# A change to a kernel

A Trainium2 kernel in raw Bass. Each change is traced through the code before it is run; then its result is given, and at the end why.

## The inputs

From the reference program:

~~~python
kernel_name = 'mk_decoder_postln_d1_seqx_r8_9449c5'
~~~

The reference program's inputs, by name, type and shape:

~~~text
x: float32 [32, 64, 128]
ctx_1024: float32 [32, 64, 128]
mask_BxS2_bf1: bool [32, 64]
L0_attn_beta: float32 [16]
L0_attn_Wq: float32 [128, 128]
L0_attn_bq: float32 [128]
L0_attn_Wk: float32 [128, 128]
L0_attn_bk: float32 [128]
L0_attn_Wv: float32 [128, 128]
L0_attn_bv: float32 [128]
L0_attn_Wo: float32 [128, 128]
L0_attn_bo: float32 [128]
L0_xattn_W_q: float32 [128, 128]
L0_xattn_W_kv: float32 [128, 256]
L0_xattn_W_c: float32 [128, 128]
L0_ffn_w_gate: float32 [128, 8]
L0_ffn_c_fc: float32 [8, 128, 384]
L0_ffn_c_proj: float32 [8, 192, 128]
~~~

## The kernel

This version passes the check below. Parts that the changes do not touch are left out, as marked.

~~~python
from contextlib import ExitStack
import numpy as np
import concourse.bass as bass
from concourse import mybir
ALU = mybir.AluOpType
ACT = mybir.ActivationFunctionType
AX = mybir.AxisListType
F32 = mybir.dt.float32
BF16 = mybir.dt.bfloat16
U32 = mybir.dt.uint32
U8 = mybir.dt.uint8
S, B, C = 32, 64, 128
N = S * B
H, D = 16, 8
T = 128
NT = N // T
CT = 4
CH = CT * T
NC = N // CH
G = 4
I = H // G
V9 = D + 1
E, K2, CAP = 8, 2, 512
F = 192
FR = F - 128
ROW = C + 2
RB = 8
EPS = 1e-5
POOL_HEADS, ACT_HEADS, DMA_HEADS = range(0, 8), range(8, 12), range(12, H)
YS = 6
PAIR = [i ^ 1 for i in range(32)]
UNUSED = 1e6
K_ID, K_TRI, K_CAUSAL = 0, 128, 256
K_COSQ, K_SINQ, K_COSK, K_SINK = 288, 352, 416, 480
K_RANK, K_BASE, K_COEF, K_HEAD = 544, 552, 560, 564
K_COLS = K_HEAD + H
# ... lines 37 to 65 left out
def decoder_layer(nc, xT_d, ctxT_d, mask_d, cols_d, bv_d, w1_d, w2_d, wg_d, fc_d, proj_d, const_d, dest_d, blank_d, out):
    with ExitStack() as ctx:
        def sb(name, shape, dt=F32):
            return ctx.enter_context(nc.sbuf_tensor(name, shape, dt))
        def sem(name):
            return ctx.enter_context(nc.semaphore(name))
        slots_d = nc.dram_tensor("slots_d", (E * CAP, ROW), F32, kind="Internal").ap()
        picks_d = nc.dram_tensor("picks_d", (K2 * N, C), F32, kind="Internal").ap()
# ... lines 74 to 103 left out
        O = [sb(f"O{i}", [128, G, I, D]) for i in range(2)]
        OT = [sb(f"OT{i}", [128, T]) for i in range(2 * CT)]
# ... lines 106 to 112 left out
        xlin, ebuf, lbuf, wbuf = ([soft[:, 2 * n + i, :] for i in range(2)] for n in range(4))
# ... lines 114 to 123 left out
        SC = [soft[:, 4 + 2 * i:6 + 2 * i, :].rearrange("p a (h b) -> p (a h) b", b=B) for i in range(2)]
        PT = [work[:, 2 * i:2 * i + 2, :].rearrange("p a (h k s) -> p (a h) k s", k=2, s=S) for i in range(2)]
# ... lines 126 to 147 left out
        Y = [wide[i][:, 0:4, :].rearrange("p a (t c) -> p (a t) c", c=C) for i in range(2)]
        Z = wide[0][:, 4:8, :].rearrange("p a (t c) -> p (a t) c", c=C)
        R = wide[1][:, 4:8, :].rearrange("p a (t c) -> p (a t) c", c=C)
        PS = [ctx.enter_context(nc.psum_tensor(f"PS{i}", [128, 512], F32)) for i in range(3)]
        PSS = [ctx.enter_context(nc.psum_tensor(f"PSS{i}", [128, 2, 512], F32)) for i in range(2)]
        PS7 = ctx.enter_context(nc.psum_tensor("PS7", [128, 512], F32))
        ld_x = [sem(f"ld_x{c}") for c in range(NC)]
        ld_w1, ld_cst, ld_cols, ld_bv = sem("ld_w1"), sem("ld_cst"), sem("ld_cols"), sem("ld_bv")
        ld_ctx, ld_w2, ld_mask, ld_dest = sem("ld_ctx"), sem("ld_w2"), sem("ld_mask"), sem("ld_dest")
        ld_wg, ld_fc, ld_pj, ld_blank = sem("ld_wg"), sem("ld_fc"), sem("ld_pj"), sem("ld_blank")
        z_wide = [sem(f"z_wide{i}") for i in range(2)]
        z_small, z_cos, z_vb, z_vb1 = sem("z_small"), sem("z_cos"), sem("z_vb"), sem("z_vb1")
        init_d = sem("init_d")
        widened = [sem(f"widened{i}") for i in range(2)]
        wide_pool, wide_act = sem("wide_pool"), sem("wide_act")
        w_ready, t_ready = sem("w_ready"), sem("t_ready")
        rope_cos, rope_sin = sem("rope_cos"), sem("rope_sin")
        act_chain, dve_chain, pool_chain = sem("act_chain"), sem("dve_chain"), sem("pool_chain")
        sc_ready, xb_ready = sem("sc_ready"), sem("xb_ready")
        tabs_ready, rows_ready, ones_ready = sem("tabs_ready"), sem("rows_ready"), sem("ones_ready")
        pe_qk, pe_v1, pe_s1, pe_pv, pe_out, pe_t1 = (sem(n) for n in ("pe_qk", "pe_v1", "pe_s1", "pe_pv", "pe_out", "pe_t1"))
        sp_abs, sp_lin, sp_exp, sp_ln, sp_done = (sem(n) for n in ("sp_abs", "sp_lin", "sp_exp", "sp_ln", "sp_done"))
        p1_ready, v1_ready = sem("p1_ready"), sem("v1_ready")
        o_norm, o_ready = sem("o_norm"), sem("o_ready")
        mv_ready, r0_ready, normed = sem("mv_ready"), sem("r0_ready"), sem("normed")
        x1T_ready = sem("x1T_ready")
        pe_rope, rope_mul, rope_done = sem("pe_rope"), sem("rope_mul"), sem("rope_done")
        pe_v2, v2_ready, pe_s2, sub_done, exp_done, pt_ready = (
            sem(n) for n in ("pe_v2", "v2_ready", "pe_s2", "sub_done", "exp_done", "pt_ready"))
        pe_t2, x2T_ready, pe_gate, gate_sub, gate_exp, mem_ready, pe_cum, slot_ready = (
            sem(n) for n in ("pe_t2", "x2T_ready", "pe_gate", "gate_sub", "gate_exp", "mem_ready", "pe_cum", "slot_ready"))
        scattered = sem("scattered")
        et_in = [sem(f"et_in{e}") for e in range(E)]
        pe_te, xeT_ready, pe_h, sil_ready, hid_ready, pe_y, ys_ready = (
# ... lines 182 to 188 left out
        ROPES = [(w, c) for c in range(NC) for w in "kq"]
        def out_psum(t):
            return (PSS[1][:, 0, :] if t < NT else PS[0])[:, (t % CT) * 128:(t % CT) * 128 + 128]
# ... lines 192 to 205 left out
        def widen_wait(eng, u):
            if u < NC:
                eng.wait_ge(sp_done, 2 * u + 1)
            else:
                eng.wait_ge(rope_done, ROPES.index(("k", u - NC)) + 1)
# ... lines 211 to 216 left out
        def widen_pool(pool, u):
            widen_wait(pool, u)
            for h in POOL_HEADS:
                ins = pool.tensor_scalar(wide[u % 2][:, h, :], narrow(u)[:, :], col(K_HEAD + h), 0.0, ALU.mult, ALU.add)
            ins.then_inc(wide_pool, 1)
        def widen_act(act, u):
            widen_wait(act, u)
            for h in ACT_HEADS:
                ins = act.activation(wide[u % 2][:, h, :], narrow(u)[:, :], ACT.Copy, scale=col(K_HEAD + h))
            ins.then_inc(wide_act, 1)
        def weigh(act, e):
            act.wait_ge(pe_y, e + 1)
            if e >= YS:
                act.wait_ge(picked[e - YS], 16 * CT)
            for j in range(CT):
                act.activation(ys[e % YS][:, j, :], PS7[:, j * C:(j + 1) * C], ACT.Copy,
                               scale=et[e][:, j, C + 1:C + 2]).then_inc(ys_ready, 1)
        def expert_psum(e):
            if e % 2:
                return PSS[1][:, 0, :], PSS[1][:, 1, :], PS[1][:, :]
            return PSS[0][:, 0, :], PSS[0][:, 1, :], PS[2][:, :]
        def rope_products(dve, n):
            w, c = ROPES[n]
            dve.wait_ge(pe_rope, n + 1)
            if n == 1:
                dve.wait_ge(tabs_ready, 2)
            if n >= 2:
                dve.wait_ge(rope_done, n - 1)
            if w == "k":
                cos = cst[:, None, K_COSK:K_COSK + B].to_broadcast([128, CH // B, B])
                sin = cst[:, None, K_SINK:K_SINK + B].to_broadcast([128, CH // B, B])
            else:
                cos, sin = (tab[:, c * CH:(c + 1) * CH].rearrange("p (s b) -> p s b", b=B) for tab in (cosq, sinq))
            v = lambda ap: ap[:, :].rearrange("p (s b) -> p s b", b=B)
            dve.stream_shuffle(rb[n % 2][:, :], PS[1][:, :], PAIR).then_inc(rope_cos, 1)
            dve.tensor_tensor(v(ra[n % 2]), v(PS[1]), cos, ALU.mult).then_inc(rope_mul, 1)
            dve.wait_ge(rope_cos, n + 1)
            dve.tensor_tensor(v(rb[n % 2]), v(rb[n % 2]), sin, ALU.mult).then_inc(rope_sin, 1)
        block = ctx.enter_context(nc.Block())
        @block.sync
        def _(sp):
            sp.dma_start(w1[:, :, :], w1_d.rearrange("p (a n) -> p a n", a=4)).then_inc(ld_w1, 16)
            for c in range(NC):
                sp.dma_start(xT[:, c * CH:(c + 1) * CH], xT_d[:, c * CH:(c + 1) * CH]).then_inc(ld_x[c], 16)
            sp.dma_start(ctxT[:, :], ctxT_d).then_inc(ld_ctx, 16)
            sp.dma_start(w2[:, :, :], w2_d.rearrange("p (a n) -> p a n", a=4)).then_inc(ld_w2, 16)
            def widen(u):
                widen_wait(sp, u)
                if u < 2:
                    sp.wait_ge(z_wide[u], 1)
                for h in DMA_HEADS:
                    sp.dma_start(wide[u % 2][D * h:D * h + D, h, :], narrow(u)[D * h:D * h + D, :]).then_inc(widened[u % 2], 16)
            for u in range(2 * NC):
                widen(u)
                if u == 0:
                    sp.dma_start(fc[:, :, :], fc_d.rearrange("p (e f) -> p e f", e=E)).then_inc(ld_fc, 16)
                    sp.dma_start(pj0[:, :, :], proj_d[:, 0:128, :].rearrange("e p n -> p e n")).then_inc(ld_pj, 16)
                    sp.wait_ge(z_small, 1)
                    sp.dma_start(pj1[64:128, :, :], proj_d[:, 128:F, :].rearrange("e p n -> p e n")).then_inc(ld_pj, 16)
                    sp.dma_start(wg[:, :], wg_d).then_inc(ld_wg, 16)
            sp.wait_ge(scattered, 16 * NT * K2)
            for e in range(E):
                sp.dma_start(et[e][:, :, :], slots_d[e * CAP:(e + 1) * CAP, :].rearrange("(p j) n -> p j n", j=CT)).then_inc(et_in[e], 16)
            for e in range(E):
                sp.wait_ge(picked[e], 16 * CT)
            for c in range(NC):
                for k in range(K2):
                    sp.dma_start(Y[k][:, c * CT:(c + 1) * CT, :],
                                 picks_d[k * N + c * CH:k * N + (c + 1) * CH, :].rearrange("(t p) n -> p t n", p=T)).then_inc(y_in[c], 16)
            out_v = out.rearrange("s b n -> (s b) n").rearrange("(t p) n -> p t n", p=T)
            for c in range(NC):
                sp.wait_ge(normed, 2 * NT + CT * (c + 1))
                sp.dma_start(out_v[:, c * CT:(c + 1) * CT, :], R[:, c * CT:(c + 1) * CT, :]).then_inc(stored, 16)
            sp.wait_ge(stored, 16 * NC)
        @block.gpsimd
        def _(pool):
            chain = [0]
            def link(ins):
                chain[0] += 1
                ins.then_inc(pool_chain, 1)
                pool.wait_ge(pool_chain, chain[0])
            first, last = DMA_HEADS[0], DMA_HEADS[-1] + 1
            pool.memset(wide[0][:, first:last, :], 0.0).then_inc(z_wide[0], 1)
            pool.memset(wide[1][:, first:last, :], 0.0).then_inc(z_wide[1], 1)
            pool.memset(pj1[:, :, :], 0.0).then_inc(z_small, 1)
            pool.memset(zero_sb[:, :], 0.0).then_inc(z_cos, 1)
            pool.wait_ge(ld_cst, 16)
            def softplus_rest(c):
                for r in range(2):
                    n = 2 * c + r
                    pool.wait_ge(sp_exp, n + 1)
                    if c:
                        pool.wait_ge(sp_done, n - 1)
                    pool.tensor_scalar(wbuf[r][:, :], ebuf[r][:, :], 1.0, -1.0, ALU.add, ALU.add).then_inc(w_ready, 1)
                    pool.wait_ge(w_ready, n + 1)
                    pool.tensor_tensor(wbuf[r][:, :], ebuf[r][:, :], wbuf[r][:, :], ALU.subtract).then_inc(t_ready, 1)
            softplus_rest(0)
            widen_pool(pool, 0)
            pool.wait_ge(ld_cols, 16)
            for c in range(NC):
                pool.wait_ge(ld_x[c], 16)
            pool.tensor_scalar(xb[:, :], xT[:, :], cols[:, 3:4], 1.0, ALU.add, ALU.mult).then_inc(xb_ready, 1)
            softplus_rest(1)
            widen_pool(pool, 1)
            pool.wait_ge(ld_mask, 16)
            link(pool.tensor_scalar(maskf[:, :], mask8[:, :], 1.0, 0.0, ALU.mult, ALU.add))
            pool.tensor_scalar(mrow[:, :], maskf[:, :], col(K_COEF), 0.0, ALU.mult, ALU.add).then_inc(rows_ready, 1)
            pool.tensor_scalar(nrow[:, :], maskf[:, :], col(K_COEF + 2), col(K_COEF + 1), ALU.mult, ALU.add).then_inc(rows_ready, 1)
            softplus_rest(2)
            widen_pool(pool, 2)
            pool.wait_ge(init_d, 16 * 2 * E)
            m3 = maskf[:, :].rearrange("p (s b) -> p s b", b=B)
            for tab, k in ((cosq, K_COSQ), (sinq, K_SINQ)):
                pool.tensor_tensor(tab[:, :].rearrange("p (s b) -> p s b", b=B), m3,
                                   cst[:, None, k:k + B].to_broadcast([128, S, B]), ALU.mult).then_inc(tabs_ready, 1)
            softplus_rest(3)
            widen_pool(pool, 3)
            def rope_sum(n):
# ... lines 335 to 342 left out
                dst = kT2[c % 2] if w == "k" else qT2[c % 2]
                pool.tensor_tensor(dst[:, :], ra[n % 2][:, :], rb[n % 2][:, :], ALU.add).then_inc(rope_done, 1)
            for n, (w, c) in enumerate(ROPES):
                rope_sum(n)
# ... lines 347 to 356 left out
            for c in range(NC):
                pool.wait_ge(y_in[c], 32)
                pool.tensor_tensor(Z[:, c * CT:(c + 1) * CT, :], Y[0][:, c * CT:(c + 1) * CT, :], Y[1][:, c * CT:(c + 1) * CT, :], ALU.add).then_inc(y_sum, 1)
        @block.scalar
        def _(act):
            chain = [0]
            def link(ins):
                chain[0] += 1
                ins.then_inc(act_chain, 1)
                act.wait_ge(act_chain, chain[0])
# ... lines 367 to 379 left out
            def softplus(c, r):
                n = 2 * c + r
                act.wait_ge(pe_qk, n + 1)
                if c:
                    act.wait_ge(sp_done, n - 1)
                act.activation(ebuf[r][:, :], PS[r][:, :], ACT.Abs, scale=scol[:, 0:1], bias=scol[:, 1 + r:2 + r]).then_inc(sp_abs, 1)
                act.activation(xlin[r][:, :], PS[r][:, :], ACT.Identity, scale=scol[:, 0:1], bias=scol[:, 1 + r:2 + r]).then_inc(sp_lin, 1)
                act.wait_ge(sp_abs, n + 1)
                act.activation(ebuf[r][:, :], ebuf[r][:, :], ACT.Exp, scale=-1.0).then_inc(sp_exp, 1)
                act.wait_ge(sp_exp, n + 1)
                act.activation(lbuf[r][:, :], ebuf[r][:, :], ACT.Ln, bias=1.0).then_inc(sp_ln, 1)
            def v1_copy(t):
                c, i = divmod(t, CT)
                act.wait_ge(pe_v1, c + 1)
                if t == 0:
                    act.wait_ge(z_vb1, 2)
                if t >= 2:
                    act.wait_ge(pe_pv, t - 1)
                for g in range(G):
                    ps = slice(32 * g, 32 * g + 32)
                    ins = act.copy(Vb1[t % 2][ps, :, g, 0:D], PS[2][ps, i * C:(i + 1) * C].rearrange("p (h d) -> p h d", d=D))
                ins.then_inc(v1_ready, 1)
            def norm_start(c):
                a, b = c * CT, (c + 1) * CT
                act.wait_ge(mv_ready, b)
                act.wait_ge(ld_cst, 16)
                link(act.activation(lnv[:, a:b], mv[:, a:b, 1], ACT.Ln, bias=col(K_COEF + 3)))
                act.activation(r0[:, a:b], lnv[:, a:b], ACT.Exp, scale=-0.5).then_inc(r0_ready, 1)
            def x1T_copy(c):
                act.wait_ge(pe_t1, CT * (c + 1))
                dst = x1T[:, :].rearrange("p (s b) -> p b s", b=B)[:, c * 4 * CT:(c + 1) * 4 * CT, :]
                act.copy(dst, PSS[1][:, 1, :].rearrange("p (b s) -> p b s", s=S)).then_inc(x1T_ready, 1)
            softplus(0, 0)
            softplus(0, 1)
            act.wait_ge(ld_cst, 16)
            widen_act(act, 0)
            act.wait_ge(ld_blank, 16)
            act.wait_ge(z_cos, 1)
            for k in range(NT + 8):
                if k < NT:
                    v1_copy(k)
                if k < CT:
                    for e in range(2 * k, 2 * k + 2):
                        rows = slice(e * CAP, (e + 1) * CAP)
                        act.dma_start(slots_d[rows, :].rearrange("(p j) n -> p (j n)", j=4), blank_sb[:, :]).then_inc(init_d, 16)
                        act.dma_start(picks_d[rows, :].rearrange("(p j) n -> p (j n)", j=4), zero_sb[:, :]).then_inc(init_d, 16)
                if k % CT == 0 and k // CT + 1 < NC:
                    softplus(k // CT + 1, 0)
                if k % CT == 1 and k // CT + 1 < NC:
                    softplus(k // CT + 1, 1)
                if k % CT == 2 and k // CT + 1 < NC:
                    widen_act(act, k // CT + 1)
                if k >= 5 and (k - 5) % CT == 0 and (k - 5) // CT < NC:
                    norm_start((k - 5) // CT)
                if k == NT + 1:
                    widen_act(act, NC)
                if k >= 7 and (k - 7) % CT == 0 and (k - 7) // CT < NC:
                    x1T_copy((k - 7) // CT)
            def v2_copy(t):
                c, i = divmod(t, CT)
                act.wait_ge(pe_v2, c + 1)
                if t == 0:
                    act.wait_ge(z_vb, 2)
                if t >= 2:
                    act.wait_ge(pe_pv, NT + t - 1)
                for g in range(G):
                    for k in range(2):
                        src = 32 * (2 * (g // 2) + k)
                        ins = act.copy(Vb2[t % 2][32 * g:32 * g + 32, k, :, g, 0:D],
                                       PS[2][src:src + 32, i * C:(i + 1) * C].rearrange("p (h d) -> p h d", d=D))
                ins.then_inc(v2_ready, 1)
            def exp2(t):
                act.wait_ge(sub_done, t + 1)
                act.activation(SC[t % 2][:, :, :], SC[t % 2][:, :, :], ACT.Exp).then_inc(exp_done, 1)
            def x2T_copy(c):
                act.wait_ge(pe_t2, c + 1)
                if c:
                    act.wait_ge(pe_gate, c)
                act.copy(x2T[:, :], PS[0][:, :]).then_inc(x2T_ready, 1)
            def gate_exp_step(c):
                act.wait_ge(gate_sub, c + 1)
                act.activation(ge[:, :, :], gl[:, :, :], ACT.Exp).then_inc(gate_exp, 1)
            for k in range(NT + 8):
                if k >= 10 and (k - 10) % CT == 0 and (k - 10) // CT < NC:
                    x2T_copy((k - 10) // CT)
                if k < NT:
                    exp2(k)
                    v2_copy(k)
                if k >= 11 and (k - 11) % CT == 0 and (k - 11) // CT < NC:
                    gate_exp_step((k - 11) // CT)
                if k >= 8 and (k - 8) % CT == 0 and (k - 8) // CT < NC:
                    norm_start(NC + (k - 8) // CT)
                if k % CT == 2 and k // CT + 1 < NC:
                    widen_act(act, NC + k // CT + 1)
            for e in range(E):
                act.wait_ge(pe_te, e + 1)
                if e >= 2:
                    act.wait_ge(pe_h, e - 1)
                act.copy(xeT[e % 2][:, :], PS[0][:, :]).then_inc(xeT_ready, 1)
                act.wait_ge(pe_h, e + 1)
                if e >= 2:
                    act.wait_ge(hid_ready, e - 1)
                pa, pm = expert_psum(e)[0], expert_psum(e)[2]
                act.activation(sil[e % 2][:, 0, :], pa, ACT.Silu)
                act.activation(sil[e % 2][64:128, 1, :], pm[0:64, :], ACT.Silu).then_inc(sil_ready, 1)
                if e:
                    weigh(act, e - 1)
            weigh(act, E - 1)
            act.preload_act_table_set("natural_log_exp_and_others")
            for c in range(NC):
                norm_start(2 * NC + c)
        @block.tensor
        def _(pe):
            def project1(c):
                pe.wait_ge(ld_x[c], 16)
                if c == 0:
                    pe.wait_ge(ld_w1, 16)
                for r in range(2):
                    if c:
                        pe.wait_ge(sp_lin, 2 * c - 1 + r)
                    pe.matmul(PS[r][:, :], w1[:, r, :], xT[:, c * CH:(c + 1) * CH], start=True, stop=True).then_inc(pe_qk, 1)
            def project_v1(c):
                if c == 0:
                    pe.wait_ge(ld_bv, 16)
                    pe.wait_ge(ld_cst, 16)
                else:
                    pe.wait_ge(v1_ready, CT * c)
                for i in range(CT):
                    t = c * CT + i
                    pe.matmul(PS[2][:, i * C:(i + 1) * C], ident, bvb[:, :], start=True, stop=False)
                    ins = pe.matmul(PS[2][:, i * C:(i + 1) * C], xT[:, t * T:(t + 1) * T], w1[:, 2, :], start=False, stop=True)
                ins.then_inc(pe_v1, 1)
            def scores1(t):
                c, i = divmod(t, CT)
                if i == 0:
                    pe.wait_ge(sp_done, 2 * c + 2)
                    pe.wait_ge(widened[c % 2], widened_dma(c))
                    pe.wait_ge(wide_pool, c + 1)
                    pe.wait_ge(wide_act, c + 1)
                if t >= 2:
                    pe.wait_ge(p1_ready, t - 1)
                for j in range(G):
                    a = i * T + j * S
                    ins = pe.matmul(PSS[0][32 * j:32 * j + 32, t % 2, :], kT[c % 2][:, a:a + S], wide[c % 2][:, :, a:a + S],
                                    start=True, stop=True)
                ins.then_inc(pe_s1, 1)
            def values1(t):
                pe.wait_ge(p1_ready, t + 1)
                pe.wait_ge(v1_ready, t + 1)
                if t:
                    pe.wait_ge(o_norm, t)
                for i in range(I):
                    for g in range(G):
                        h = I * g + i
                        ins = pe.matmul(pv_psum[32 * g:32 * g + 32, i * G * V9:(i + 1) * G * V9],
                                        P1[t % 2][:, h, :], Vb1[t % 2][:, h, :, :].rearrange("p g v -> p (g v)"), start=True, stop=True)
                ins.then_inc(pe_pv, 1)
# ... lines 537 to 542 left out
            def bank1_free():
                pe.wait_ge(rope_mul, issued["rope"])
                pe.wait_ge(rope_cos, issued["rope"])
                if issued["gate"]:
                    pe.wait_ge(gate_sub, issued["gate"])
                if issued["count"]:
                    pe.wait_ge(slot_ready, issued["count"])
            def project_out(cc):
                layer, c = divmod(cc, NC)
                pe.wait_ge(o_ready, CT * (cc + 1))
                if cc == 0:
                    pe.wait_ge(xb_ready, 1)
                    pe.wait_ge(ld_cst, 16)
                if layer:
                    bank0_free()
                    issued["out"] += 1
                elif c:
                    pe.wait_ge(normed, CT * c)
                res = x1T if layer else xb
                for t in range(cc * CT, (cc + 1) * CT):
                    i = t - layer * NT
                    pe.matmul(out_psum(t), OT[t % (2 * CT)][:, :], w2[:, 3, :] if layer else w1[:, 3, :], start=True, stop=False)
                    ins = pe.matmul(out_psum(t), res[:, i * T:(i + 1) * T], ident, start=False, stop=True)
                ins.then_inc(pe_out, 1)
            def turn1(c):
                if c:
                    pe.wait_ge(x1T_ready, c)
                for i in range(CT):
                    pe.wait_ge(normed, c * CT + i + 1)
                    pe.transpose(PSS[1][:, 1, i * T:(i + 1) * T], x1n[c % 2][:, i, :], ident).then_inc(pe_t1, 1)
            def rope(n):
                w, c = ROPES[n]
                if n == 0:
                    pe.wait_ge(ld_w2, 16)
                    pe.wait_ge(ld_ctx, 16)
                    pe.wait_ge(sp_lin, 2 * NC)
                else:
                    bank1_free()
                issued["rope"] += 1
                if n == 1:
                    pe.wait_ge(x1T_ready, NC)
                src = (ctxT if w == "k" else x1T)[:, c * CH:(c + 1) * CH]
                pe.matmul(PS[1][:, :], w2[:, 1 if w == "k" else 0, :], src, start=True, stop=True).then_inc(pe_rope, 1)
            def values2_in(c):
                if c == 0:
                    pe.wait_ge(v1_ready, NT)
                else:
                    pe.wait_ge(v2_ready, CT * c)
                for i in range(CT):
                    t = c * CT + i
                    ins = pe.matmul(PS[2][:, i * C:(i + 1) * C], ctxT[:, t * T:(t + 1) * T], w2[:, 2, :], start=True, stop=True)
                ins.then_inc(pe_v2, 1)
            def scores2(t):
# ... lines 596 to 618 left out
                ins.then_inc(pe_s2, 1)
            def values2(t):
                pe.wait_ge(pt_ready, t + 1)
                pe.wait_ge(v2_ready, t + 1)
                if t:
                    pe.wait_ge(o_norm, NT + t)
                for i in range(I):
                    for k in range(2):
                        for g in range(G):
                            h = I * g + i
                            ins = pe.matmul(pv_psum[32 * g:32 * g + 32, i * G * V9:(i + 1) * G * V9], PT[t % 2][:, h, k, :],
                                            Vb2[t % 2][:, k, h, :, :].rearrange("p g v -> p (g v)"), start=(k == 0), stop=(k == 1))
                ins.then_inc(pe_pv, 1)
            def turn2(c):
                bank0_free()
                issued["turn"] += 1
                for i in range(CT):
                    t = c * CT + i
                    pe.wait_ge(normed, NT + t + 1)
                    ins = pe.transpose(PS[0][:, i * T:(i + 1) * T], xrow[:, t, 0, 0:C], ident)
                ins.then_inc(pe_t2, 1)
            def gate(c):
                if c == 0:
                    pe.wait_ge(ld_wg, 16)
                bank1_free()
                issued["gate"] += 1
                pe.wait_ge(x2T_ready, c + 1)
                for i in range(CT):
                    ins = pe.matmul(gate_psum[:, i * E:(i + 1) * E], x2T[:, i * T:(i + 1) * T], wg[:, :], start=True, stop=True)
                ins.then_inc(pe_gate, 1)
            def count(c):
                pe.wait_ge(mem_ready, c + 1)
                bank1_free()
                issued["count"] += 1
                if c == 0:
                    pe.wait_ge(ones_ready, 2)
                pe.matmul(cum_psum, tri[:, :], mem[:, :, :].rearrange("p t e -> p (t e)"), start=True, stop=True)
                for j in range(CT):
                    m = CT - j
                    ins = pe.matmul(cum_psum[:, (j + 1) * E:], ones[:, :], mem[:, j:j + 1, :].to_broadcast([128, m, E]),
                                    start=False, stop=True, skip_group_check=True)
                ins.then_inc(pe_cum, 1)
            project1(0)
            for k in range(NT + 8):
                if k % CT == 0 and k < NT:
                    project_v1(k // CT)
                if k % CT == 0 and k // CT + 1 < NC:
                    project1(k // CT + 1)
                if k < NT:
                    scores1(k)
                if 1 <= k <= NT:
                    values1(k - 1)
                if k >= 5 and (k - 5) % CT == 0 and (k - 5) // CT < NC:
                    project_out((k - 5) // CT)
                if k == NT - 2:
                    rope(0)
                if k >= 7 and (k - 7) % CT == 0 and (k - 7) // CT < NC:
                    turn1((k - 7) // CT)
            rope(1)
            for k in range(NT + 9):
                if k < NT:
                    scores2(k)
                if k < NT and k % CT == 0:
                    values2_in(k // CT)
                if k % CT == 1 and k // CT + 1 < NC:
                    rope(2 * (k // CT + 1))
                if k % CT == 3 and k // CT + 1 < NC:
                    rope(2 * (k // CT + 1) + 1)
                if k >= 10 and (k - 10) % CT == 0 and (k - 10) // CT < NC:
                    turn2((k - 10) // CT)
                if 2 <= k <= NT + 1:
                    values2(k - 2)
                for off, step in ((12, count), (10, gate), (7, lambda c: project_out(NC + c))):
                    if k >= off and (k - off) % CT == 0 and (k - off) // CT < NC:
                        step((k - off) // CT)
            def turn_rows(e):
                pe.wait_ge(et_in[e], 16)
                if e:
                    pe.wait_ge(xeT_ready, e)
                for j in range(CT):
                    ins = pe.transpose(PS[0][:, j * T:(j + 1) * T], et[e][:, j, 0:C], ident)
                ins.then_inc(pe_te, 1)
            def hidden(e):
                if e == 0:
                    pe.wait_ge(ld_fc, 16)
                pe.wait_ge(xeT_ready, e + 1)
                if e >= 2:
                    pe.wait_ge(hid_ready, e - 1)
                pa, pg, pm = expert_psum(e)
                x = xeT[e % 2][:, :]
                pe.matmul(pa, fc[:, e, 0:128], x, start=True, stop=True)
                pe.matmul(pg, fc[:, e, 128:256], x, start=True, stop=True)
                pe.matmul(pm[0:64, :], fc[:, e, 256:320], x, start=True, stop=True)
                pe.matmul(pm[64:128, :], fc[:, e, 320:384], x, start=True, stop=True).then_inc(pe_h, 1)
            def expert_out(e):
                if e == 0:
                    pe.wait_ge(ld_pj, 32)
                else:
                    pe.wait_ge(ys_ready, CT * e)
                pe.wait_ge(hid_ready, e + 1)
                for j in range(CT):
                    o = PS7[:, j * C:(j + 1) * C]
                    pe.matmul(o, hid[e % 2][:, 0, j * T:(j + 1) * T], pj0[:, e, :], start=True, stop=False)
                    ins = pe.matmul(o, hid[e % 2][:, 1, j * T:(j + 1) * T], pj1[:, e, :], start=False, stop=True)
                ins.then_inc(pe_y, 1)
            turn_rows(0)
            for e in range(E):
                hidden(e)
                if e + 1 < E:
                    turn_rows(e + 1)
                expert_out(e)
        @block.vector
        def _(dve):
            chain = [0]
            def link(ins):
                chain[0] += 1
                ins.then_inc(dve_chain, 1)
                dve.wait_ge(dve_chain, chain[0])
            for i in range(2):
# ... lines 738 to 741 left out
            def softplus(c, r):
                n = 2 * c + r
                dve.wait_ge(sp_ln, n + 1)
                dve.wait_ge(sp_lin, n + 1)
                link(dve.scalar_tensor_tensor(xlin[r][:, :], xlin[r][:, :], 0.0, lbuf[r][:, :], ALU.max, ALU.add))
                if c >= 2 and r == 0:
                    dve.wait_ge(widened[c % 2], widened_dma(c - 2))
                    dve.wait_ge(wide_pool, c - 1)
                    dve.wait_ge(wide_act, c - 1)
                if c >= 2 and r == 1:
                    dve.wait_ge(pe_s1, CT * (c - 1))
                dve.wait_ge(t_ready, n + 1)
                dst = (qT if r == 0 else kT)[c % 2]
                dve.tensor_tensor(dst[:, :], xlin[r][:, :], wbuf[r][:, :], ALU.add).then_inc(sp_done, 1)
            def causal(t):
                dve.wait_ge(pe_s1, t + 1)
                if t == 0:
                    dve.wait_ge(ld_cst, 16)
                if t >= 2:
                    dve.wait_ge(pe_pv, t - 1)
                dve.tensor_tensor(P1[t % 2][:, :, :], PSS[0][:, t % 2, :].rearrange("p (h s) -> p h s", s=S),
                                  cst[:, None, K_CAUSAL:K_CAUSAL + S].to_broadcast([128, H, S]), ALU.mult).then_inc(p1_ready, 1)
            def attn_out(t):
                dve.wait_ge(pe_pv, t + 1)
                pv = pv_psum.rearrange("p (i g v) -> p i g v", i=I, g=G)
                link(dve.reciprocal(rden[:, t % 2, :, :], pv[:, :, :, D]))
                dve.tensor_tensor(O[t % 2][:, :, :, :].rearrange("p g i d -> p i g d"), pv[:, :, :, 0:D],
                                  rden[:, t % 2, :, :, None].to_broadcast([128, I, G, D]), ALU.mult).then_inc(o_norm, 1)
                dve.wait_ge(o_norm, t + 1)
                if t >= 2 * CT:
                    dve.wait_ge(pe_out, t // CT - 1)
                dve.transpose(OT[t % (2 * CT)][:, :], O[t % 2][:, :, :, :].rearrange("p g i d -> p (g i d)")).then_inc(o_ready, 1)
            def moments(c, src):
# ... lines 775 to 777 left out
                for t in range(c * CT, (c + 1) * CT):
                    dve.bn_aggr(mv[:, t, :], stats[:, t, :]).then_inc(mv_ready, 1)
            def moments_out(c):
                dve.wait_ge(pe_out, c + 1)
                moments(c, out_psum)
            def norm(c, src, dst):
                a, b = c * CT, (c + 1) * CT
                dve.wait_ge(r0_ready, c + 1)
                link(dve.tensor_tensor(r1[:, a:b], r0[:, a:b], r0[:, a:b], ALU.mult))
                link(dve.scalar_tensor_tensor(r1[:, a:b], mv[:, a:b, 1], EPS, r1[:, a:b], ALU.add, ALU.mult))
                link(dve.tensor_scalar(r1[:, a:b], r1[:, a:b], -0.5, 1.5, ALU.mult, ALU.add))
                link(dve.tensor_tensor(rstd[:, a:b], r1[:, a:b], r0[:, a:b], ALU.mult))
                for t in range(a, b):
                    d, s = dst(t), src(t)
                    dve.tensor_scalar(d, s, mv[:, t, 0:1], rstd[:, t:t + 1], ALU.subtract, ALU.mult).then_inc(normed, 1)
            def norm1(c):
                if c >= 2:
                    dve.wait_ge(pe_t1, CT * (c - 1))
                norm(c, out_psum, lambda t: x1n[c % 2][:, t % CT, :])
            def norm2(c):
                norm(NC + c, lambda t: out_psum(t)[:, None, :].to_broadcast([128, K2, C]), lambda t: xrow[:, t - NT, :, 0:C])
            softplus(0, 0)
            softplus(0, 1)
            for k in range(NT + 7):
                if k < NT:
                    causal(k)
                if 1 <= k <= NT:
                    attn_out(k - 1)
                if k >= 5 and (k - 5) % CT == 0 and (k - 5) // CT < NC:
                    moments_out((k - 5) // CT)
                if k % CT == 1 and k // CT + 1 < NC:
                    softplus(k // CT + 1, 0)
                if k % CT == 2 and k // CT + 1 < NC:
                    softplus(k // CT + 1, 1)
                if k == 2:
                    dve.memset(ones[:, :], 1.0).then_inc(ones_ready, 1)
                    dve.tensor_copy(tri[:, :], cst[:, K_TRI:K_TRI + 128]).then_inc(ones_ready, 1)
                    dve.memset(carry[0][:, :], 0.0)
                    dve.memset(mem[:, :, :], 0.0)
                    for i in range(2):
                        link(dve.memset(Vb2[i][:, :, :, :, :].rearrange("p k h g v -> p (k h g v)"), 0.0))
                        for g in range(G):
                            ins = dve.memset(Vb2[i][32 * g:32 * g + 32, :, :, g, D:V9], 1.0)
                        ins.then_inc(z_vb, 1)
                if k >= 6 and (k - 6) % CT == 0 and (k - 6) // CT < NC:
                    norm1((k - 6) // CT)
                if k == NT:
                    rope_products(dve, 0)
            def maxsub(t):
                dve.wait_ge(pe_s2, t + 1)
                link(dve.tensor_reduce(mx2[:, t % 2, :], PSS[t % 2][:, :, :].rearrange("p a (h b) -> p (a h) b", b=B), AX.X, ALU.max))
                if t >= 2:
                    dve.wait_ge(pt_ready, t - 1)
                dve.tensor_tensor(SC[t % 2][:, :, :], PSS[t % 2][:, :, :].rearrange("p a (h b) -> p (a h) b", b=B),
                                  mx2[:, t % 2, :, None].to_broadcast([128, H, B]), ALU.subtract).then_inc(sub_done, 1)
            def turn_probs(t):
                dve.wait_ge(exp_done, t + 1)
                if t >= 2:
                    dve.wait_ge(pe_pv, NT + t - 1)
                dve.transpose(PT[t % 2][:, :, :, :].rearrange("p h k s -> p (h k s)"), SC[t % 2][:, :, :].rearrange("p h b -> p (h b)")).then_inc(pt_ready, 1)
            def route_a(c):
                dve.wait_ge(pe_gate, c + 1)
                p = gate_psum.rearrange("p (t e) -> p t e", e=E)
                link(dve.tensor_reduce(g1[:, :], p, AX.X, ALU.max))
                dve.tensor_tensor(gl[:, :, :], p, g1[:, :, None].to_broadcast([128, CT, E]), ALU.subtract).then_inc(gate_sub, 1)
            def route_b(c):
                dve.wait_ge(gate_exp, c + 1)
                link(dve.tensor_reduce(g1[:, :], ge[:, :, :], AX.X, ALU.add))
# ... lines 846 to 856 left out
                if c:
                    dve.wait_ge(pe_cum, c)
                dve.tensor_tensor(mem[:, 0:CT, :], pick[:, 0, :, :], pick[:, 1, :, :], ALU.add).then_inc(mem_ready, 1)
                dve.tensor_copy(xrow[:, c * CT:(c + 1) * CT, :, C + 1].rearrange("p t k -> p k t"), gm[:, :, :])
            def route_c(c):
                dve.wait_ge(pe_cum, c + 1)
                cum = cum_psum.rearrange("p (t e) -> p t e", e=E)
                link(dve.tensor_tensor(pos[:, :, :], cum[:, 0:CT, :], carry[c % 2][:, None, :].to_broadcast([128, CT, E]), ALU.add))
                dve.tensor_tensor(carry[(c + 1) % 2][:, :], cum[:, CT, :], carry[c % 2][:, :], ALU.add)
                for k in range(K2):
                    link(dve.tensor_tensor(pp[:, k, :, :], pos[:, :, :], pick[:, k, :, :], ALU.mult))
                    link(dve.tensor_tensor(pq[:, k, :, :], pick[:, k, :, :], cst[:, None, K_BASE:K_BASE + E].to_broadcast([128, CT, E]), ALU.mult))
                link(dve.tensor_reduce(psel[:, :, :], pp[:, :, :, :], AX.X, ALU.add))
                link(dve.tensor_reduce(bsel[:, :, :], pq[:, :, :, :], AX.X, ALU.add))
                link(dve.tensor_scalar(over[:, :, :], psel[:, :, :], float(CAP), UNUSED, ALU.is_ge, ALU.mult))
                link(dve.tensor_tensor(psel[:, :, :], psel[:, :, :], bsel[:, :, :], ALU.add))
                dve.tensor_tensor(slot[:, c * CT:(c + 1) * CT, :].rearrange("p t k -> p k t"), psel[:, :, :], over[:, :, :], ALU.add).then_inc(slot_ready, 1)
            rope_products(dve, 1)
            dve.wait_ge(ld_dest, 16)
            dve.tensor_copy(xrow[:, :, :, C].bitcast(U32), dest[:, :, :])
            for k in range(NT + 10):
                for off, step in ((11, route_a), (12, route_b)):
                    if k >= off and (k - off) % CT == 0 and (k - off) // CT < NC:
                        step((k - off) // CT)
                if k < NT:
                    maxsub(k)
                if 3 <= k <= NT + 2:
                    attn_out(NT + k - 3)
                if 1 <= k <= NT:
                    turn_probs(k - 1)
                if k % CT == 1 and k // CT + 1 < NC:
                    rope_products(dve, 2 * (k // CT + 1))
                if k % CT == 3 and k // CT + 1 < NC:
                    rope_products(dve, 2 * (k // CT + 1) + 1)
                for off, step in ((8, lambda c: moments_out(NC + c)), (9, norm2), (13, route_c)):
                    if k >= off and (k - off) % CT == 0 and (k - off) // CT < NC:
                        step((k - off) // CT)
            dve.wait_ge(pe_pv, 2 * NT)
            for i in range(2):
                link(dve.memset(hid[i][0:64, 1, :], 0.0))
            for e in range(E):
                pa, pg, pm = expert_psum(e)
                dve.wait_ge(sil_ready, e + 1)
                if e >= 2:
                    dve.wait_ge(pe_y, e - 1)
                dve.tensor_tensor(hid[e % 2][:, 0, :], sil[e % 2][:, 0, :], pg, ALU.mult)
                dve.tensor_tensor(hid[e % 2][64:128, 1, :], sil[e % 2][64:128, 1, :], pm[64:128, :], ALU.mult).then_inc(hid_ready, 1)
            for c in range(NC + 1):
                if c < NC:
                    dve.wait_ge(y_sum, c + 1)
                    a, b = c * CT, (c + 1) * CT
                    link(dve.tensor_tensor(Z[:, a:b, :], Z[:, a:b, :], xrow[:, a:b, 0, 0:C], ALU.add))
                    moments(2 * NC + c, lambda t: Z[:, t - 2 * NT, :])
                if c:
                    norm(2 * NC + c - 1, lambda t: Z[:, t - 2 * NT, :], lambda t: R[:, t - 2 * NT, :])
# ... lines 912 to 931 left out
def kernel(**inputs):
# ... lines 933 to 936 left out
    for name, a in _lay_out(inputs).items():
        a = np.ascontiguousarray(a)
        arrays[f"in_{name}"] = a
        args.append(nc.dram_tensor(f"in_{name}", a.shape, mybir.dt.from_np(a.dtype), kind="ExternalInput").ap())
    out = nc.dram_tensor("out_0", (S, B, C), F32, kind="ExternalOutput").ap()
# ... lines 942 to 945 left out
~~~

## The check

Each version is built for the chip and then run in the instruction-level simulator with its race detector on. The run must end, and the outputs must be finite and agree with the reference within bounds. A version can fail by a data race, a semaphore race, a deadlock, NaN or inf, wrong values, a read of memory that it has not written, or a refusal by the build. The simulator fills memory that was never written with NaN and refuses most reads of bytes that still belong to an earlier tile. The race detector takes semaphore waits and drains, with what follows from them, as order. Queue order serves between TensorE's matmuls and transposes, except in the row-tile case below; on another engine it does not order a compute instruction's write after an earlier compute instruction's read, whatever the distance. It also counts as data races, when nothing orders them, two engines on one PSUM bank and 32-partition quadrant, reads included; two matmuls from different row tiles of one tiling mode into one bank and quadrant; and two Pool instructions in which different Q7 cores both read or both write the same 16 partitions, the cores being counted from each operand's start partition. A wait on an engine's compute instruction covers its earlier compute instructions. Most reads of SBUF or PSUM bytes last written under another tensor's name are refused, padding included.

## Change 1, to the kernel above

~~~diff
--- before.py
+++ after.py
@@ -24,7 +24,6 @@
 F = 192
 FR = F - 128
 ROW = C + 2
-RB = 8
 EPS = 1e-5
 POOL_HEADS, ACT_HEADS, DMA_HEADS = range(0, 8), range(8, 12), range(12, H)
 YS = 6
@@ -160,7 +159,7 @@
         init_d = sem("init_d")
         widened = [sem(f"widened{i}") for i in range(2)]
         wide_pool, wide_act = sem("wide_pool"), sem("wide_act")
-        w_ready, t_ready = sem("w_ready"), sem("t_ready")
+        t_ready = sem("t_ready")
         rope_cos, rope_sin = sem("rope_cos"), sem("rope_sin")
         act_chain, dve_chain, pool_chain = sem("act_chain"), sem("dve_chain"), sem("pool_chain")
         sc_ready, xb_ready = sem("sc_ready"), sem("xb_ready")
@@ -252,6 +251,8 @@
             dve.tensor_tensor(v(ra[n % 2]), v(PS[1]), cos, ALU.mult).then_inc(rope_mul, 1)
             dve.wait_ge(rope_cos, n + 1)
             dve.tensor_tensor(v(rb[n % 2]), v(rb[n % 2]), sin, ALU.mult).then_inc(rope_sin, 1)
+        def due(k, off):
+            return [(k - off) // CT] if k >= off and (k - off) % CT == 0 and (k - off) // CT < NC else []
         block = ctx.enter_context(nc.Block())
         @block.sync
         def _(sp):
@@ -305,12 +306,10 @@
                 for r in range(2):
                     n = 2 * c + r
                     pool.wait_ge(sp_exp, n + 1)
-                    if c:
-                        pool.wait_ge(sp_done, n - 1)
-                    pool.tensor_scalar(wbuf[r][:, :], ebuf[r][:, :], 1.0, -1.0, ALU.add, ALU.add).then_inc(w_ready, 1)
-                    pool.wait_ge(w_ready, n + 1)
-                    pool.tensor_tensor(wbuf[r][:, :], ebuf[r][:, :], wbuf[r][:, :], ALU.subtract).then_inc(t_ready, 1)
-            softplus_rest(0)
+                    pool.wait_ge(sp_done, n - 1)
+                    link(pool.tensor_scalar(wbuf[r][:, :], ebuf[r][:, :], 1.0, 1.0, ALU.mult, ALU.add))
+                    link(pool.tensor_scalar(wbuf[r][:, :], wbuf[r][:, :], -1.0, 1.0, ALU.mult, ALU.add))
+                    pool.tensor_tensor(wbuf[r][:, :], ebuf[r][:, :], wbuf[r][:, :], ALU.add).then_inc(t_ready, 1)
             widen_pool(pool, 0)
             pool.wait_ge(ld_cols, 16)
             for c in range(NC):
@@ -415,7 +414,7 @@
             widen_act(act, 0)
             act.wait_ge(ld_blank, 16)
             act.wait_ge(z_cos, 1)
-            for k in range(NT + 8):
+            for k in range(NT + 6):
                 if k < NT:
                     v1_copy(k)
                 if k < CT:
@@ -429,12 +428,12 @@
                     softplus(k // CT + 1, 1)
                 if k % CT == 2 and k // CT + 1 < NC:
                     widen_act(act, k // CT + 1)
-                if k >= 5 and (k - 5) % CT == 0 and (k - 5) // CT < NC:
-                    norm_start((k - 5) // CT)
+                for c in due(k, 7):
+                    norm_start(c)
                 if k == NT + 1:
                     widen_act(act, NC)
-                if k >= 7 and (k - 7) % CT == 0 and (k - 7) // CT < NC:
-                    x1T_copy((k - 7) // CT)
+                for c in due(k, 9):
+                    x1T_copy(c)
             def v2_copy(t):
                 c, i = divmod(t, CT)
                 act.wait_ge(pe_v2, c + 1)
@@ -459,32 +458,40 @@
             def gate_exp_step(c):
                 act.wait_ge(gate_sub, c + 1)
                 act.activation(ge[:, :, :], gl[:, :, :], ACT.Exp).then_inc(gate_exp, 1)
-            for k in range(NT + 8):
-                if k >= 10 and (k - 10) % CT == 0 and (k - 10) // CT < NC:
-                    x2T_copy((k - 10) // CT)
+            for k in range(NT + 9):
+                for c in due(k, 12):
+                    gate_exp_step(c)
                 if k < NT:
                     exp2(k)
-                    v2_copy(k)
-                if k >= 11 and (k - 11) % CT == 0 and (k - 11) // CT < NC:
-                    gate_exp_step((k - 11) // CT)
-                if k >= 8 and (k - 8) % CT == 0 and (k - 8) // CT < NC:
-                    norm_start(NC + (k - 8) // CT)
-                if k % CT == 2 and k // CT + 1 < NC:
+                for c in due(k, 9):
+                    norm_start(NC + c)
+                if k % CT == 1 and k // CT + 1 < NC:
                     widen_act(act, NC + k // CT + 1)
-            for e in range(E):
+                if 1 <= k <= NT:
+                    v2_copy(k - 1)
+                for c in due(k, 10):
+                    x2T_copy(c)
+            def xeT_copy(e):
                 act.wait_ge(pe_te, e + 1)
                 if e >= 2:
                     act.wait_ge(pe_h, e - 1)
                 act.copy(xeT[e % 2][:, :], PS[0][:, :]).then_inc(xeT_ready, 1)
+            def silu(e):
                 act.wait_ge(pe_h, e + 1)
                 if e >= 2:
                     act.wait_ge(hid_ready, e - 1)
                 pa, pm = expert_psum(e)[0], expert_psum(e)[2]
                 act.activation(sil[e % 2][:, 0, :], pa, ACT.Silu)
                 act.activation(sil[e % 2][64:128, 1, :], pm[0:64, :], ACT.Silu).then_inc(sil_ready, 1)
-                if e:
-                    weigh(act, e - 1)
-            weigh(act, E - 1)
+            xeT_copy(0)
+            xeT_copy(1)
+            silu(0)
+            for e in range(E):
+                if e + 2 < E:
+                    xeT_copy(e + 2)
+                if e + 1 < E:
+                    silu(e + 1)
+                weigh(act, e)
             act.preload_act_table_set("natural_log_exp_and_others")
             for c in range(NC):
                 norm_start(2 * NC + c)
@@ -659,38 +666,41 @@
                                     start=False, stop=True, skip_group_check=True)
                 ins.then_inc(pe_cum, 1)
             project1(0)
-            for k in range(NT + 8):
+            for k in range(NT + 6):
                 if k % CT == 0 and k < NT:
                     project_v1(k // CT)
+                if k < NT:
+                    scores1(k)
                 if k % CT == 0 and k // CT + 1 < NC:
                     project1(k // CT + 1)
-                if k < NT:
-                    scores1(k)
-                if 1 <= k <= NT:
-                    values1(k - 1)
-                if k >= 5 and (k - 5) % CT == 0 and (k - 5) // CT < NC:
-                    project_out((k - 5) // CT)
+                for c in due(k, 7):
+                    project_out(c)
+                if 2 <= k <= NT + 1:
+                    values1(k - 2)
                 if k == NT - 2:
                     rope(0)
-                if k >= 7 and (k - 7) % CT == 0 and (k - 7) // CT < NC:
-                    turn1((k - 7) // CT)
+                for c in due(k, 9):
+                    turn1(c)
             rope(1)
-            for k in range(NT + 9):
+            for k in range(NT + 10):
                 if k < NT:
                     scores2(k)
-                if k < NT and k % CT == 0:
-                    values2_in(k // CT)
-                if k % CT == 1 and k // CT + 1 < NC:
+                if k % CT == 0 and k // CT + 1 < NC:
                     rope(2 * (k // CT + 1))
-                if k % CT == 3 and k // CT + 1 < NC:
+                for c in due(k, 1):
+                    values2_in(c)
+                if k % CT == 2 and k // CT + 1 < NC:
                     rope(2 * (k // CT + 1) + 1)
-                if k >= 10 and (k - 10) % CT == 0 and (k - 10) // CT < NC:
-                    turn2((k - 10) // CT)
-                if 2 <= k <= NT + 1:
-                    values2(k - 2)
-                for off, step in ((12, count), (10, gate), (7, lambda c: project_out(NC + c))):
-                    if k >= off and (k - off) % CT == 0 and (k - off) // CT < NC:
-                        step((k - off) // CT)
+                for c in due(k, 8):
+                    project_out(NC + c)
+                for c in due(k, 10):
+                    turn2(c)
+                for c in due(k, 11):
+                    gate(c)
+                for c in due(k, 13):
+                    count(c)
+                if 3 <= k <= NT + 2:
+                    values2(k - 3)
             def turn_rows(e):
                 pe.wait_ge(et_in[e], 16)
                 if e:
@@ -722,10 +732,13 @@
                     ins = pe.matmul(o, hid[e % 2][:, 1, j * T:(j + 1) * T], pj1[:, e, :], start=False, stop=True)
                 ins.then_inc(pe_y, 1)
             turn_rows(0)
+            turn_rows(1)
+            hidden(0)
             for e in range(E):
-                hidden(e)
+                if e + 2 < E:
+                    turn_rows(e + 2)
                 if e + 1 < E:
-                    turn_rows(e + 1)
+                    hidden(e + 1)
                 expert_out(e)
         @block.vector
         def _(dve):
@@ -750,7 +763,11 @@
                     dve.wait_ge(wide_act, c - 1)
                 if c >= 2 and r == 1:
                     dve.wait_ge(pe_s1, CT * (c - 1))
-                dve.wait_ge(t_ready, n + 1)
+                if c:
+                    dve.wait_ge(t_ready, n - 1)
+                else:
+                    link(dve.tensor_scalar(wbuf[r][:, :], ebuf[r][:, :], 1.0, -1.0, ALU.add, ALU.add))
+                    link(dve.tensor_tensor(wbuf[r][:, :], ebuf[r][:, :], wbuf[r][:, :], ALU.subtract))
                 dst = (qT if r == 0 else kT)[c % 2]
                 dve.tensor_tensor(dst[:, :], xlin[r][:, :], wbuf[r][:, :], ALU.add).then_inc(sp_done, 1)
             def causal(t):
@@ -798,17 +815,17 @@
                 norm(NC + c, lambda t: out_psum(t)[:, None, :].to_broadcast([128, K2, C]), lambda t: xrow[:, t - NT, :, 0:C])
             softplus(0, 0)
             softplus(0, 1)
-            for k in range(NT + 7):
+            for k in range(NT + 5):
+                if 3 <= k <= NT + 2:
+                    attn_out(k - 3)
                 if k < NT:
                     causal(k)
-                if 1 <= k <= NT:
-                    attn_out(k - 1)
-                if k >= 5 and (k - 5) % CT == 0 and (k - 5) // CT < NC:
-                    moments_out((k - 5) // CT)
                 if k % CT == 1 and k // CT + 1 < NC:
                     softplus(k // CT + 1, 0)
                 if k % CT == 2 and k // CT + 1 < NC:
                     softplus(k // CT + 1, 1)
+                for c in due(k, 7):
+                    moments_out(c)
                 if k == 2:
                     dve.memset(ones[:, :], 1.0).then_inc(ones_ready, 1)
                     dve.tensor_copy(tri[:, :], cst[:, K_TRI:K_TRI + 128]).then_inc(ones_ready, 1)
@@ -819,8 +836,8 @@
                         for g in range(G):
                             ins = dve.memset(Vb2[i][32 * g:32 * g + 32, :, :, g, D:V9], 1.0)
                         ins.then_inc(z_vb, 1)
-                if k >= 6 and (k - 6) % CT == 0 and (k - 6) // CT < NC:
-                    norm1((k - 6) // CT)
+                for c in due(k, 8):
+                    norm1(c)
                 if k == NT:
                     rope_products(dve, 0)
             def maxsub(t):
@@ -875,22 +892,26 @@
             dve.wait_ge(ld_dest, 16)
             dve.tensor_copy(xrow[:, :, :, C].bitcast(U32), dest[:, :, :])
             for k in range(NT + 10):
-                for off, step in ((11, route_a), (12, route_b)):
-                    if k >= off and (k - off) % CT == 0 and (k - off) // CT < NC:
-                        step((k - off) // CT)
+                if 4 <= k <= NT + 3:
+                    attn_out(NT + k - 4)
+                for c in due(k, 9):
+                    moments_out(NC + c)
                 if k < NT:
                     maxsub(k)
-                if 3 <= k <= NT + 2:
-                    attn_out(NT + k - 3)
                 if 1 <= k <= NT:
                     turn_probs(k - 1)
-                if k % CT == 1 and k // CT + 1 < NC:
+                for c in due(k, 9):
+                    norm2(c)
+                if k % CT == 0 and k // CT + 1 < NC:
                     rope_products(dve, 2 * (k // CT + 1))
-                if k % CT == 3 and k // CT + 1 < NC:
+                if k % CT == 2 and k // CT + 1 < NC:
                     rope_products(dve, 2 * (k // CT + 1) + 1)
-                for off, step in ((8, lambda c: moments_out(NC + c)), (9, norm2), (13, route_c)):
-                    if k >= off and (k - off) % CT == 0 and (k - off) // CT < NC:
-                        step((k - off) // CT)
+                for c in due(k, 11):
+                    route_a(c)
+                for c in due(k, 12):
+                    route_b(c)
+                for c in due(k, 13):
+                    route_c(c)
             dve.wait_ge(pe_pv, 2 * NT)
             for i in range(2):
                 link(dve.memset(hid[i][0:64, 1, :], 0.0))
~~~

### Trace

1. Diff in order:
 - `RB` and `w_ready` go. `due(k, off)` is added.
 - Pool `softplus_rest`: the call for c=0 goes; `wbuf` takes three ops, two of them linked on `pool_chain`; `t_ready` counts from n=2.
 - Act loop 1: `norm_start` at offset 7, `x1T_copy` at 9, 22 trips.
 - Act loop 2: `v2_copy(k-1)`, widening at k%4==1, norm 9, x2T 10, gate exp 12, 25 trips.
 - Act experts: `xeT_copy` two ahead, `silu` one ahead.
 - PE loop 1: `project1` after `scores1`, out 7, `values1(k-2)`, `turn1` 9.
 - PE loop 2: ropes at k%4 = 0 and 2, `values2_in` 1, out 8, turn 10, gate 11, count 13, `values2(k-3)`, 26 trips. Experts are skewed.
 - DVE softplus: `wbuf` computed locally for c=0, otherwise `t_ready >= n-1`.
 - DVE loop 1: `attn_out(k-3)` first, moments 7, norm 8, 21 trips. Loop 2: `attn_out(NT+k-4)` first, moments/norm2 9, ropes at 0/2, routes 11/12/13.

2. Trip counts, NT=16, NC=4, CT=4. Loop 1: `due(k,9)` gives 9, 13, 17, 21, inside 22 trips; DVE `due(k,8)` ends at 20 of 0..20; `attn_out(15)` falls at k=18. Loop 2: PE count ends at 25 of 0..25; Act gate exp at 24 of 0..24; DVE `route_c` at 25; `attn_out(31)` at k=19. No call is lost.

3. Softplus residual. For c=0, does DVE read `ebuf` after Exp? It waits `sp_ln >= n+1`; Ln follows Exp on Act, and that Ln itself waited for `sp_exp`. `wbuf` is written and linked before its read. For n=2 Pool waits `sp_exp` 3 and `sp_done` 1, so DVE's last use of `wbuf[0]` has ended. Pool's first `t_ready` increment meets DVE's wait n-1=1; n=7 gives 6, the sixth and last. Value: 1-(1+e), then +e, equals e-((1+e)-1), the old expression. The next overwrite of `ebuf` by Act waits `sp_done >= n-1`, which follows `t_ready`. All operands are SBUF fp32, legal on Pool and DVE, and `link` exists in both blocks.

4. Does moving `project1(1)` behind `scores1(0)` close a cycle? `scores1(0)` needs `sp_done` 2, `wide_pool` 1, `wide_act` 1 and the DMA widening. Both DVE softplus calls and `widen_act(act, 0)` come before their loops; `widen_pool(pool, 0)` no longer sits behind anything from PE. For c=2, `scores1(8)` needs `project1(2)`, issued at k=4. `softplus(2,0/1)` runs on Act at k=4,5 and DVE at k=5,6. No cycle.

5. Loop 1 attention, trip t. `causal(t)` waits `pe_pv >= t-1`, meaning `values1(t-2)`, issued on PE in the same trip. That needs `o_norm >= t-2`, given by `attn_out(t-3)`, which DVE now runs before `causal(t)`. At t=8: `attn_out(5)` waits `pe_pv` 6, issued at PE k=7; then `values1(6)` runs, then `causal(8)`. `v1_copy(8)` needs `pe_pv` 7, also `values1(6)`. `project_v1(2)` at k=8 needs `v1_ready` 8; `v1_copy(7)` needs `values1(5)` from PE k=7. This chain advances.

6. Projection and norm. `project_out(0)` at k=7 needs `o_ready` 4: `attn_out(3)` at DVE k=6, after `values1(3)` at PE k=5. `project_out(1)` at k=11 needs `normed` 4, from `norm1(0)` at DVE k=8, after Act `norm_start(0)` at k=7. Bank 5 is therefore read before it is rewritten. `turn1(0)` follows at k=9. OT reuse: `attn_out(8)` at k=11 waits `pe_out` 1 from k=7. O reuse two tiles later passes a DVE `link` in the intervening `attn_out`, which covers the earlier transpose.

7. Phase change. `rope_products(dve, 0)` stays at k=16, but `attn_out(14)` and `(15)` now come later. Are old reads still open? It waits `pe_rope`; `causal(15)` covers all `scores1` reads of `wide` and `kT`. The definitions of `ra`, `rb` and the waits in `rope_sum` are left out, so overlap with P1 cannot be read from the print. `widen_act(act, NC)` at k=17 needs `rope_done` 1, whose DVE part is at k=16 and waits only for `r0_ready` 3 from Act k=15. No printed cycle.

8. Loop 2 attention. `turn_probs(t)` at k=t+1 waits `values2(t-2)`, in PE trip t+1. At t=9, PE k=10: `scores2(10)`, `rope(7)` needs `rope_mul` 7 (DVE k=8), `turn2(0)` needs norm2(0) (DVE k=9), then `values2(7)` needs `o_norm` 23, from `attn_out(22)`, first at DVE k=10. `v2_ready` 8 comes from Act k=8. All are earlier. `values2_in(1)` at k=5 needs `v2_ready` 4, from Act k=4, whose `pe_pv` 18 is `values2(1)` at PE k=4.

9. Could norm2 stall in its own trip? At k=9 DVE runs `moments_out(NC)`, then `maxsub(9)`, then norm2. Act runs `exp2(9)`, satisfied by that maxsub, then `norm_start(NC)`. Closed by `maxsub` standing ahead of norm2.

10. The earlier ropes: `wide[u % 2]` is rewritten after `rope_done` 2c+1. `rope_products(2c)` is at DVE k=4c-4, after `maxsub(4c-4)`, which waits `pe_s2` 4c-3 and so covers tiles to 4c-5 of chunk c-2. The `widened` increments stay ordered likewise. Act widens at k=4c-3, ahead of `scores2(4c)`.

11. Routing, bank 1. rope(7) k=10, gate(0) k=11 after `rope_mul` 8 (DVE k=10), gate_sub DVE k=11, exp Act k=12, `route_b` k=12, count(0) PE k=13, `route_c` k=13; gate(1) at k=15 waits `slot_ready` 1. Bank 0 alternates out 8, turn 10, out 12; x2T copy at Act k=10 precedes out 12. The body of `bank0_free` is left out, but its users keep their order.

12. Experts. PE: `turn_rows(e+2)` waits `xeT_ready` e+2, from Act's preceding trip. `xeT_copy(e+2)` waits `pe_h` e+1, so `xeT[e%2]` is free. `hidden(e+1)` for e>=1 waits `hid_ready` e, which follows `silu(e-1)` and DVE's products, so its three banks are free. `expert_out(e)` waits `ys_ready` 4e, from `weigh(e-1)`, which follows `silu(e)`, itself fed by `hidden(e)` before `expert_out(e-1)`. Last trip e=7: only `expert_out(7)` and `weigh(7)`. Act and DVE share `pm` in different quadrants; the Trainium skill's PSUM page lets those be accessed together.

13. Weighing up: no printed line yields a fault. The riskiest new access is Pool and DVE sharing `wbuf` and `ebuf`, closed by `pool.wait_ge(sp_done, n - 1)` and `dve.wait_ge(t_ready, n - 1)`. What is left is unseen aliasing around `rope_products(dve, 0)`, and any unseen use of `RB`. The forecast is a pass.

Verdict before the run: it passes the check (chance of passing: 86 in 100).

### Result

The version passed the check.

## Why change 1 passed

A near version deadlocked:

~~~text
DeadlockException: Deadlock detected!
simulate(): machine quiescent with 31 timeline(s) still parked — deadlock:
  core 0 I-101: parked on SemWait { wait: SyncWait { sync_type: semaphore, id: 159, ant_name: Some("rope_done"), wait_mode: sem_ge_imm, wait_value: Some(5), wait_reg: None }, receive_overhead_ns: 0 }
  core 0 I-1805: parked on SemWait { wait: SyncWait { sync_type: semaphore, id: 161, ant_name: Some("v2_ready"), wait_mode: sem_ge_imm, wait_value: Some(4), wait_reg: None }, receive_overhead_ns: 29 }
[cut]
~~~

From that version to this one:

~~~diff
--- before.py
+++ after.py
@@ -464,9 +464,10 @@
                 if k < NT:
                     exp2(k)
-                    v2_copy(k)
                 for c in due(k, 9):
                     norm_start(NC + c)
                 if k % CT == 1 and k // CT + 1 < NC:
                     widen_act(act, NC + k // CT + 1)
+                if 1 <= k <= NT:
+                    v2_copy(k - 1)
                 for c in due(k, 10):
                     x2T_copy(c)
@@ -685,8 +686,8 @@
                 if k < NT:
                     scores2(k)
-                if k < NT and k % CT == 0:
-                    values2_in(k // CT)
                 if k % CT == 0 and k // CT + 1 < NC:
                     rope(2 * (k // CT + 1))
+                for c in due(k, 1):
+                    values2_in(c)
                 if k % CT == 2 and k // CT + 1 < NC:
                     rope(2 * (k // CT + 1) + 1)
~~~

The weakest place is the ring between `v2_copy`, `values2_in` and `values2`. `values2_in(1)` waits `pe.wait_ge(v2_ready, CT * c)`, so it needs `v2_copy(3)`. That copy waits `act.wait_ge(pe_pv, NT + t - 1)`, 18, and the eighteenth increment is `values2(1)`, which PE issues at k=4 through `values2(k - 3)`.

In the near version `values2_in(1)` stood at k=4, ahead of `values2(1)` on the same in-order queue. PE waited for `v2_ready` 4, Act for `pe_pv` 18, and neither could move. I-1805, parked on `v2_ready` 4, is likely this PE wait. I-101, parked on `rope_done` 5, is a follower, likely a widening for u = NC+2: `rope(4)` also stood behind `values2_in(1)`.

Here `for c in due(k, 1)` puts `values2_in(1)` at k=5, after `values2(1)`. The line `v2_copy(k - 1)` puts `v2_copy(4)` at Act k=5, in step with the `pe_v2` 2 that it needs. Whether the PE move alone would suffice is not run.

The rule comes from the code: a wait must not stand ahead, on its own queue, of the instruction that its increment depends on. The message shows the result of breaking it.

On a chip. No chip run of this version is shown, and a pass in the simulator leaves that open.

The trace in hindsight. The forecast was right. Step 8 decided it: `values2_in(1)` at k=5, `v2_copy(3)` at Act k=4, `pe_pv` 18 from `values2(1)` at PE k=4, all recounted correct. Step 13 named the `wbuf` sharing as riskiest instead, though its waits do close that.

Step 4 is false in "no longer sits behind anything from PE": `widen_pool(pool, 0)` waits `sp_done` 1, which follows `pe_qk` from `project1(0)`.

Step 7 is false in "waits only for r0_ready 3": `rope_products(dve, 0)` also waits `pe_rope` 1, and `attn_out(13)` in that trip waits `pe_pv` 14.

Steps 7 and 11 left the `rope_sum` waits, the `ra`/`rb` aliasing and `bank0_free` open, and step 13 the unseen uses of `RB`; the pass settles these for the simulator.

To carry over. When a software pipeline's consumer is moved a trip later, recount for each refill of a shared buffer whether its wait leads back, through the copy on the other engine, to an instruction issued later on the same queue.
